# A change to a kernel

A Trainium2 kernel in raw Bass. Each change is traced through the code before it is run; then its result is given, and at the end why.

## The inputs

From the reference program:

~~~python
kernel_name = 'mk_flamingo_gated_d2_seqx_r8_b286d2'
~~~

The reference program's inputs, by name, type and shape:

~~~text
x: float32 [4, 256, 128]
ctx_512: float32 [4, 512, 64]
g_xattn: float32 [2]
g_ffn: float32 [2]
L0_xattn_Wk: float32 [128, 128]
L0_xattn_bk: float32 [128]
L0_xattn_Wq: float32 [128, 128]
L0_xattn_bq: float32 [128]
L0_xattn_Wv: float32 [128, 128]
L0_xattn_bv: float32 [128]
L0_xattn_Wck: float32 [64, 128]
L0_xattn_bck: float32 [128]
L0_xattn_Wcq: float32 [128, 128]
L0_xattn_bcq: float32 [128]
L0_xattn_Wcv: float32 [64, 128]
L0_xattn_bcv: float32 [128]
L0_xattn_Wp: float32 [128, 128]
L0_xattn_bp: float32 [128]
L0_ffn_gate_w: float32 [8, 128]
L0_ffn_wi_gate: float32 [8, 512, 128]
L0_ffn_wi_up: float32 [8, 512, 128]
L0_ffn_wo: float32 [8, 128, 512]
L1_xattn_Wq: float32 [128, 128]
L1_xattn_bq: float32 [128]
L1_xattn_Wk: float32 [64, 128]
L1_xattn_bk: float32 [128]
L1_xattn_Wv: float32 [64, 128]
L1_xattn_bv: float32 [128]
L1_ffn_Wg: float32 [8, 128]
L1_ffn_bg: float32 [8]
L1_ffn_w1: float32 [8, 256, 128]
L1_ffn_w2: float32 [8, 128, 128]
~~~

## The kernel

This version passes the check below. Parts that the changes do not touch are left out, as marked.

~~~python
from contextlib import ExitStack
import concourse.bass as bass
from concourse import mybir
F32 = mybir.dt.float32
BF16 = mybir.dt.bfloat16
U32 = mybir.dt.uint32
ALU = mybir.AluOpType
ACT = mybir.ActivationFunctionType
AX = mybir.AxisListType
P = 128
BANK = 512
EPS = 1e-5
# ... lines 13 to 17 left out
def flamingo_gated_kernel(nc, a, out):
    B, S, D = a["x"].shape
    SC, DC = a["ctx_512"].shape[1:]
    H = 16
    HD = D // H
    SCALE = float(HD) ** -0.5
    NT = B * S // P
    QT = S // P
    NC = B * SC // P
    CT = SC // P
    TOK = B * S
# ... lines 29 to 32 left out
    assert D == P and QT == 2 and CT == 4 and NF1 == 1 and NF0 == 4 and E == 8 and HD == 8
    PAIR, PAR = H // 2, 2
    NPROD = len(Q_PART)
    GROUP = 64 // HD
    M_ROW = NPROD
    QW = 2 * S
    KW = S + SC
    XW = QW + KW
    HA = HD + 1
    QUAD = 4
    ZW = 4 * (D + 1)
    NPT = 2 * 3 * QUAD
    P_BATCHES = 3
    S2_BANK, S2_RING = 4, 3
    ctx = ExitStack()
    with ctx:
        def sb(name, shape, dt=F32):
            return ctx.enter_context(nc.sbuf_tensor(name, shape, dt))
        def sem(name):
            return ctx.enter_context(nc.semaphore(name))
# ... lines 53 to 98 left out
        v_aug = sb("v_aug", [P, NT + NC, H, HA])
        N_P_PARTS = P_BATCHES * 3 * XW // (2 * BANK)
        N_P_MORE = NPT - 2 * (2 * XW // BANK) - N_P_PARTS
        p_more = sb("p_more", [P, N_P_MORE * BANK])
        p_slots = [x.rearrange("p (s n) -> p s n", n=BANK)[:, i, :]
# ... lines 104 to 108 left out
        ot_sb = sb("ot_sb", [P, BANK])
        nmax = sb("nmax", [P, 2, QT, PAR, PAIR // 2, 2])
        nmax_r = sb("nmax_r", [P, QT * PAR, PAIR])
        nmax_p = sb("nmax_p", [P, 2, QT * PAR, 3, PAIR], BF16)
        nmax_t = sb("nmax_t", [2 * PAR * 3 * PAIR // 2, 2, S], BF16)
        o_sb = sb("o_sb", [P, 2, 2 * QT, QUAD, HA])
        o_rec = sb("o_rec", [P, 2, 2 * QT, QUAD])
        o_n = sb("o_n", [P, 2, 2 * QT, QUAD, HD])
        y_sb, y_t = h_sb, h_t
# ... lines 118 to 140 left out
        assert 0 < ST_ROWS[2] <= P and SLOTS % 64 == 0
# ... lines 142 to 171 left out
        psum = ctx.enter_context(nc.psum_tensor("psum", [P, 8 * BANK], F32))
        def bank(i, n=1):
            return psum[:, i * BANK:(i + n) * BANK]
# ... lines 175 to 186 left out
        rstd_in = [sem(f"rstd_in{i}") for i in range(4)]
        h_in = [sem(f"h_in{i}") for i in range(4)]
        job_done = sem("job_done")
        job_act = sem("job_act")
        high_act = sem("high_act")
        rest_in = sem("rest_in")
        mid_in = sem("mid_in")
        parts_in = sem("parts_in")
        early_in = sem("early_in")
        self_in = sem("self_in")
        cat_in = [sem(f"cat_in{n}") for n in range(B)]
        s1_full = sem("s1_full")
        s1_free = sem("s1_free")
        split_in = sem("split_in")
        mrow_in = [sem(f"mrow_in{n}") for n in range(2 * B)]
        s2_full = sem("s2_full")
        p_in = sem("p_in")
        masked = sem("masked")
        pv_done = sem("pv_done")
# ... lines 206 to 211 stand in the diff
        yt_full = sem("yt_full")
        yt_act = sem("yt_act")
        yt_dve = sem("yt_dve")
        gw_full = sem("gw_full")
        gw_in = sem("gw_in")
        proj_full = sem("proj_full")
        x1_in = sem("x1_in")
        x3_in = sem("x3_in")
        x4_in = sem("x4_in")
        ht_full = [sem(f"ht_full{i}") for i in range(4)]
        ht_act = [sem(f"ht_act{i}") for i in range(4)]
        ht_dve = [sem(f"ht_dve{i}") for i in range(4)]
        lg_full = [sem(f"lg_full{i}") for i in range(2)]
        gap_in = [sem(f"gap_in{i}") for i in range(2)]
        e_gap_in = [sem(f"e_gap_in{i}") for i in range(2)]
        pick_in = sem("pick_in")
        zeroed = sem("zeroed")
        put_in = sem("put_in")
        back_in = sem("back_in")
# ... lines 231 to 262 left out
            def link(ins):
                count[0] += 1
                ins.then_inc(s, 1)
                eng.wait_ge(s, count[0])
            return link
        assert NC // 4 == B
# ... lines 269 to 285 left out
        def units_of(part):
            first = PP * (part % 2)
            u = [("cross", part, t, pair) for t in range(QT) for pair in range(first, first + PP)]
            u += [("late", part, 1, g) for g in range(first // 2, (first + PP) // 2)]
            return u + [("early", part, 0, first // 4)]
        TURN_LAG = 2
        N1 = len(units_of(0))
        pass1 = []
        for n in range(NPART):
# ... lines 295 to 297 left out
            pass1 += u
        pass1.append(("turn", NPART - 1))
        turn_at = {u[1]: i for i, u in enumerate(pass1) if u[0] == "turn"}
        split_after = {b: max(i for i, u in enumerate(pass1) if u[0] != "turn" and u[1] == b)
                       for b in range(NPART)}
        LEAD = N1 + 7
        def pass1_before(step):
            return min(len(pass1), LEAD + -(-step * (N1 + 1) // (3 * PP)))
        NHEAD = B * H
        def q_cols(kind):
            return kind * S
        def k_cols(kind):
            return kind * S
        NHT = TOK // BANK
        TPH = BANK // P
# ... lines 313 to 319 left out
        O_BANK = 7
        TAKE_AT = 0
# ... lines 322 to 330 left out
        HALF_AFTER = 1
        DN_BANK = [6, 7, 1, 0]
        def taken_after(i):
            return 0 if i < WEIGH_AFTER else min(i, 2 * (i - WEIGH_AFTER) + 1)
        LG_BANK = [6, 0]
        def every(cat, b, r):
            return cat[r:P:GROUP, b]
        def lay_out_q(b):
            for r in range(NPROD):
                yield every(qcat, b, r), parts[:, b, Q_PART[r], 0:QW]
        def lay_out_k(b, first, end):
            for r in range(NPROD):
                yield every(kcat, b, r)[:, :, first:end], parts[:, b, K_PART[r], QW + first:QW + end]
        SPLIT_DVE = 2
        def wait_laid(eng, b):
            eng.wait_ge(cat_in[b], 16 * 2 * NPROD)
            if b == 0:
                eng.wait_ge(self_in, 16 * NPROD)
        NG = NHEAD // QUAD
# ... lines 350 to 363 stand in the diff
            return 6 * (head // 2) + 2 * part + head % 2
        @block.sync
        def _(sp):
            x_in, c_in = a["x"].rearrange("b (t p) d -> p (b t) d", p=P), a["ctx_512"].rearrange("b (t p) d -> p (b t) d", p=P)
            sp.dma_start(x_sb[:, 0:QT, :], x_in[:, 0:QT, :]).then_inc(in_x[0], 16)
            sp.dma_start(c_sb[:, 0:CT, :], c_in[:, 0:CT, :]).then_inc(in_ctx[0], 16)
            for w, name in ((w_q, "Wq"), (w_cq, "Wcq"), (w_k, "Wk")):
                sp.dma_start(w[:, :], a["L0_xattn_" + name]).then_inc(in_wq, 16)
            sp.dma_start(x_sb[:, QT:NT, :], x_in[:, QT:NT, :]).then_inc(in_x[1], 16)
            sp.dma_start(c_sb[:, CT:NC, :], c_in[:, CT:NC, :]).then_inc(in_ctx[1], 16)
            def pad(b):
                for r in (M_ROW, M_ROW + 1):
                    sp.dma_start(every(kcat, b, r), ones_b[:, :]).then_inc(pad_in[b], 16)
                    sp.dma_start(every(qcat, b, r), zeros[:, 0:QW // 2].bitcast(BF16)).then_inc(pad_in[b], 16)
            def lay_out_batch(b):
                sp.wait_ge(parts_in, b + 1)
                for q, k in zip(lay_out_q(b), lay_out_k(b, 0, KW)):
                    for dst, src in (q, k):
                        sp.dma_start(dst, src).then_inc(cat_in[b], 16)
# ... lines 383 to 385 left out
            for dst, src in lay_out_k(0, S, KW):
# ... lines 387 to 391 left out
            for dst, src in lay_out_k(0, 0, S):
# ... lines 393 to 397 left out
            def load_late():
# ... lines 399 to 404 left out
                load(b1_row[:, :], a["L1_xattn_bq"].unsqueeze(0))
                for w, n in ((w1_k, "k"), (w1_v, "v")):
                    load(w[0:DC, :], a["L1_xattn_W" + n])
                    load(w[DC:DC + 1, :], a["L1_xattn_b" + n].unsqueeze(0))
                assert count[0] == N_IN_LATE, count[0]
# ... lines 410 to 415 left out
            for n in range(NPART):
                sp.wait_ge(s1_free, turn_at[n] + 1)
# ... lines 418 to 429 left out
                if n in (2, 3):
                    for rows, w in zero_rows[n - 2:n - 1]:
                        n_each = rows.shape[0] * rows.shape[1] // P // w
                        sp.dma_start(rows.rearrange("r d -> (r d)").rearrange("(p m w) -> p m w", p=P, w=w),
                                     zeros[:, 0:w].unsqueeze(1).to_broadcast([P, n_each, w])).then_inc(zeroed, 16)
                if n == 4:
                    sp.wait_ge(s2_full, 3 * H * 2)
# ... lines 437 to 447 left out
            for e in range(E):
# ... lines 449 to 454 left out
                if e == E - 1:
# ... lines 456 to 458 left out
                    for s in range(NHT):
                        half = slice(s * TPH, (s + 1) * TPH)
# ... lines 461 to 463 left out
            for s in range(NHT):
                sp.wait_ge(x4_in, s + 1)
                sp.dma_start(out_v[:, s * TPH:(s + 1) * TPH, :], x_sb[:, s * TPH:(s + 1) * TPH, :]).then_inc(stored, 16)
            sp.wait_ge(stored, 16 * NHT)
        @block.gpsimd
        def _(pool):
# ... lines 470 to 481 left out
            def rstd_group(i, first, end):
                tiles = slice(first, end)
                pool.wait_ge(stats_in[i], end)
                link(pool.tensor_scalar(ln_rstd[:, tiles], ln_mv[:, tiles, 1], EPS, None, ALU.add))
# ... lines 486 to 510 left out
            link(pool.tensor_scalar(rank_off[:, :], rank_off[:, :], CAPACITY - 0.5, float(TOK), ALU.is_ge, ALU.mult))
            const(pool.tensor_scalar(rank_off[:, :], rank_off[:, :], -1.0, None, ALU.add))
            for k in range(2):
                const(pool.memset(slot_base[:, k, :], float(k * CAPACITY - 1)))
            const(pool.memset(v_aug[:, :, :, HD:HA], 1.0))
# ... lines 516 to 524 left out
            def normalise(n):
                pool.wait_ge(rec_in, n + 1)
                link(pool.tensor_tensor(o_n[:, n % 2].rearrange("p k h d -> p (k h) d"),
                                        o_sb[:, n % 2].rearrange("p k h d -> p (k h) d")[:, :, 0:HD],
                                        o_rec[:, n % 2].rearrange("p k h -> p (k h)").unsqueeze(2)
                                        .to_broadcast([P, 2 * QT * QUAD, HD]), ALU.mult))
                b, at = n // (H // QUAD), n % (H // QUAD) * QUAD * HD
                pool.tensor_tensor(y_sb[:, QT * b:QT * (b + 1), at:at + QUAD * HD],
                                   o_n[:, n % 2, 0:QT].rearrange("p t h d -> p t (h d)"),
                                   o_n[:, n % 2, QT:2 * QT].rearrange("p t h d -> p t (h d)"),
                                   ALU.add).then_inc(y_in, 1)
            def add_bias():
                pool.wait_ge(in_late, 16 * N_IN_LATE)
                pool.wait_ge(tanh_in, 1)
                link(pool.tensor_scalar(bp_g[:, :], b_p[:, :], tanh_g[:, 0:1], None, ALU.mult))
                pool.tensor_tensor(x1_sb[:, :, :], x_sb[:, :, :], bp_g[:, :].unsqueeze(1).to_broadcast([P, NT, D]),
                                   ALU.add).then_inc(xb_in, 1)
            for head in range(NHEAD):
                if head == 5 * QUAD:
                    add_bias()
                pool.wait_ge(p_in, s2_place[unit_of(head, 0)] + 1)
# ... lines 546 to 556 stand in the diff
            for t in range(NT):
                for k in range(2):
                    pool.indirect_dma_start(out=rows_in[0:E * SLOTS, :],
                                            out_offset=bass.IndirectOffsetOnAxis(ap=put_at[:, k, t:t + 1], axis=0),
                                            in_=h_rows[:, t, :], in_offset=None, bounds_check=E * SLOTS - 1,
                                            oob_is_err=False).then_inc(put_out, 16)
            pool.wait_ge(back_in, 2)
            for e in range(E):
                pool.wait_ge(dn_taken[0], e + 1)
                for t in range(NST):
                    m = ST_ROWS[t]
                    pool.indirect_dma_start(out=rows_back[:, :],
                                            out_offset=bass.IndirectOffsetOnAxis(ap=back_at[0:m, e, t:t + 1], axis=0),
                                            in_=eo[0:m, e % 2, t, :], in_offset=None, bounds_check=2 * TOK - 1,
                                            oob_is_err=False).then_inc(eo_out[e % 2], 16)
            rstd(2)
            rstd(3)
        @block.scalar
        def _(act):
            link = linker(act, act_step)
# ... lines 577 to 581 left out
            act.dma_start(w_ck[DC:DC + 1, :], a["L0_xattn_bck"].unsqueeze(0)).then_inc(in_wck, 16)
            for c, name in ((B_Q, "bq"), (B_CQ, "bcq"), (B_K, "bk")):
                act.dma_start(b_rows[c:c + 1, :], a["L0_xattn_" + name].unsqueeze(0)).then_inc(in_wq, 16)
# ... lines 585 to 589 left out
            for j, (kind, i) in enumerate(jobs):
                if j == job_at("k", 0) + 1:
                    load(w_v[:, :], a["L0_xattn_Wv"])
                    load(b_v[DC:DC + 1, :], a["L0_xattn_bv"].unsqueeze(0))
                    load(w_cv[0:DC, :], a["L0_xattn_Wcv"])
                    load(w_cv[DC:DC + 1, :], a["L0_xattn_bcv"].unsqueeze(0))
                    load(gates[:, 0:2], a["g_xattn"].partition_broadcast(P))
                    load(gates[:, 2:4], a["g_ffn"].partition_broadcast(P))
                    assert count[0] == N_IN_W, count[0]
# ... lines 599 to 608 left out
                elif kind == "xt":
                    act.activation(h_t[:, i * S:(i + 1) * S], src[:, 0:S], ACT.Copy).then_inc(job_act, 1)
                elif kind == "bias":
                    act.activation(b_col[:, :], src[:, 0:3], ACT.Copy).then_inc(job_act, 1)
                elif kind == "q":
                    act.wait_ge(job_act, taken_count(job_at("bias", 0)))
                    act.activation(dst[:, 0:S], src[:, 0:S], ACT.Identity, bias=b_col[:, B_Q:B_Q + 1])
                    act.activation(dst[:, S:QW], src[:, S:QW], ACT.Identity,
                                   bias=b_col[:, B_CQ:B_CQ + 1]).then_inc(job_act, 1)
                elif kind == "k":
                    act.activation(dst[:, QW:QW + S], src[:, 0:S], ACT.Identity,
                                   bias=b_col[:, B_K:B_K + 1]).then_inc(job_act, 1)
                elif kind == "v":
                    act.activation(v_aug[:, QT * i:QT * (i + 1), :, 0:HD],
                                   src[:, 0:QT * D].rearrange("p (t h d) -> p t h d", t=QT, h=H),
                                   ACT.Copy).then_inc(job_act, 1)
                elif kind == "cv":
                    act.activation(v_aug[:, NT + CT * i:NT + CT * (i + 1), :, 0:HD],
                                   src.rearrange("p (t h d) -> p t h d", t=CT, h=H), ACT.Copy).then_inc(job_act, 1)
                else:
                    act.activation(dst[:, QW + S:XW], src[:, :], ACT.Copy).then_inc(job_act, 1)
# ... lines 630 to 634 left out
            def take_values(n):
                act.wait_ge(pv_done, n + 1)
                if n >= 1:
                    act.wait_ge(o_full, n)
                act.activation(ot_sb[:, :], bank(O_BANK), ACT.Copy).then_inc(ot_in, 1)
            act.wait_ge(parts_in, B)
            parts_under = {}
            for i in range(N_P_PARTS):
                for n in range(i * 2 * BANK // (3 * XW), ((i + 1) * 2 * BANK - 1) // (3 * XW) + 1):
                    if n not in parts_under.values():
                        parts_under[NPT - N_P_PARTS + i] = n
            def take_sums(n):
                act.wait_ge(o_full, n + 1)
                if n >= 2:
                    act.wait_ge(y_in, n - 1)
                act.activation(o_sb[:, n % 2], s2_bank(ot_place[n]).rearrange("p (k h c) -> p k h c", k=2 * QT, h=QUAD)
                               [:, :, :, 0:HA], ACT.Copy).then_inc(p_in, 1)
            for u in range(3 * NHEAD):
                head, w = 2 * (u // 6) + u % 2, (S + P if u % 6 < 2 else BANK)
                if u in parts_under:
                    wait_laid(act, parts_under[u])
                act.wait_ge(s2_full, u + 1)
                if u >= NPT and u % (3 * QUAD) == 0:
                    act.wait_ge(pv_done, u // (3 * QUAD) - 1)
# ... lines 659 to 672 stand in the diff
                act.wait_ge(ht_full[i], 1)
                act.activation(h_t[:, 0:BANK], bank(0), ACT.Copy).then_inc(ht_act[i], 1)
            def weigh(layer):
                act.wait_ge(gap_in[layer], 1)
                act.activation(e_gap[:, :], gap[:, :], ACT.Exp).then_inc(e_gap_in[layer], 1)
            def take_weights(e, j):
                k = 3 * e + j
                act.wait_ge(tr_full[0], k + 1)
                if e >= 2:
                    act.wait_ge(dn_full[0], e - 1)
                act.activation(w_t[:, e % 2, j, :], bank(k % 2), ACT.Copy).then_inc(wt_in[0], 1)
            def routed_experts():
                def take_down(e):
                    act.wait_ge(dn_full[0], e + 1)
                    if e >= 2:
                        act.wait_ge(eo_out[e % 2], 48 * (e // 2))
                    act.activation(eo[:, e % 2, 0:2], bank(6)[:, 0:2 * D].rearrange("p (t d) -> p t d", t=2), ACT.Copy)
                    act.activation(eo[0:ST_ROWS[2], e % 2, 2], bank(6)[0:ST_ROWS[2], 2 * D:3 * D],
                                   ACT.Copy).then_inc(dn_taken[0], 1)
                for e in range(E):
# ... lines 693 to 745 left out
        def _(dve):
# ... lines 747 to 751 left out
            def halves(s):
                return range(s * TPH, (s + 1) * TPH)
# ... lines 754 to 760 left out
            def normalise(i, s, x):
                dve.wait_ge(rstd_in[i], s + 1)
                for t in range(*groups_of(i)[s]):
                    dve.tensor_scalar(h_sb[:, t, :], x[:, t, :], ln_mv[:, t, 0:1], ln_rstd[:, t:t + 1],
                                      ALU.subtract, ALU.mult).then_inc(h_in[i], 1)
# ... lines 766 to 770 left out
            normalise(0, 0, x_sb)
# ... lines 772 to 776 left out
            def split(b, first, end, last):
                cols = slice(first, end)
                link(dve.tensor_copy(parts[:, b, 0, cols], qk[:, b, cols]))
                ins = dve.tensor_tensor(qk_r[:, b, cols], qk[:, b, cols], parts[:, b, 0, cols], ALU.subtract)
# ... lines 781 to 785 left out
                link(dve.tensor_copy(parts[:, b, 1, cols], qk_r[:, b, cols]))
                ins = dve.tensor_tensor(parts[:, b, 2, cols], qk_r[:, b, cols], parts[:, b, 1, cols], ALU.subtract)
                ins.then_inc(parts_in if last else early_in, 1)
            dve.wait_ge(job_act, taken_count(job_at("ck", 0)))
            split(0, QW + S, XW, False)
            statistics(0, 2, x_sb)
            normalise(0, 1, x_sb)
            dve.wait_ge(job_act, taken_count(job_at("q", 0)))
            split(0, 0, QW, False)
            normalise(0, 2, x_sb)
            dve.wait_ge(job_act, taken_count(job_at("k", 0)))
            split(0, QW, QW + S, True)
            for b in range(1, SPLIT_DVE):
                dve.wait_ge(job_act, taken_count(job_at("ck", b)))
                split(b, 0, XW, True)
            def split_max(n):
                dve.wait_ge(s1_free, split_after[n] + 1)
                whole = nmax[:, n % 2].rearrange("p t r q k -> p (t r) (q k)")
                part = [nmax_p[:, n % 2, :, i, :] for i in range(3)]
                link(dve.tensor_copy(part[0], whole))
                link(dve.tensor_tensor(nmax_r[:, :, :], whole, part[0], ALU.subtract))
                link(dve.tensor_copy(part[1], nmax_r[:, :, :]))
                dve.tensor_tensor(part[2], nmax_r[:, :, :], part[1], ALU.subtract).then_inc(split_in, 1)
            def divide(n):
                dve.wait_ge(p_in, ot_place[n] + 1)
# ... lines 811 to 818 stand in the diff
                src = bank(2 * (i % 2), 2)
                if u[0] == "turn":
                    if u[1] >= 2:
                        dve.wait_ge(mrow_in[u[1] - 2], 16 * PAR)
                    dve.tensor_copy(nmax_t[:, u[1] % 2, :],
                                    src[0:2 * PAR * 3 * PP, 0:S // 2].bitcast(BF16)).then_inc(s1_free, 1)
                else:
                    kind, b, t, g = u
                    n = {"cross": 1, "late": 2, "early": 4}[kind]
                    g %= PP // n
                    dst = nmax[:, b % 2, t, :, :, int(kind == "cross")]
                    dve.tensor_reduce(dst[:, :, n * g:n * (g + 1)],
                                      src.rearrange("p (r q k) -> p r q k", r=PAR, q=n),
                                      AX.X, ALU.max, negate=True).then_inc(s1_free, 1)
                    if i == split_after[b]:
                        split_max(b)
                if i == 1:
                    wait_taken(dve, max(j for j in range(len(jobs)) if job_bank[j] == O_BANK))
# ... lines 837 to 842 stand in the diff
            dve.tensor_copy(gw_t[:, :, :], bank(4)[:, 0:2 * E].rearrange("p (l e) -> p l e", l=2))
            dve.tensor_copy(b1_col[:, :], bank(4)[:, 2 * E:2 * E + 1]).then_inc(gw_in, 1)
            dve.wait_ge(xb_in, 1)
            for s in range(NHT):
                half = x1_sb[:, s * TPH:(s + 1) * TPH, :].rearrange("p t d -> p (t d)")
                dve.wait_ge(proj_full, s + 1)
                dve.scalar_tensor_tensor(out=half, in0=bank(2 + s), scalar=tanh_g[:, 0:1], in1=half,
                                         op0=ALU.mult, op1=ALU.add).then_inc(x1_in, 1)
            def take_ht(i):
                dve.wait_ge(ht_full[i], 2)
                dve.tensor_copy(h_t[:, BANK:TOK], bank(1)).then_inc(ht_dve[i], 1)
            def choose(layer):
                dve.wait_ge(lg_full[layer], 1)
                src = bank(LG_BANK[layer])[:, 0:NT * E].rearrange("p (t e) -> p t e", t=NT)
                if layer == 0:
                    link(dve.tensor_copy(lg[:, :, :], src))
                else:
                    link(dve.tensor_tensor(lg[:, :, :], src, b_g[:, :].unsqueeze(1).to_broadcast([P, NT, E]), ALU.add))
                for t in range(NT):
# ... lines 862 to 868 left out
                link(dve.tensor_tensor(pick[:, :, :, :].rearrange("p k t e -> p (k t) e"),
                                       iota_e[:, :].unsqueeze(1).to_broadcast([P, 2 * NT, E]),
                                       top_f[:, :, :].rearrange("p k t -> p (k t)").unsqueeze(2)
                                       .to_broadcast([P, 2 * NT, E]), ALU.is_equal))
                if layer == 0:
                    dve.tensor_copy(pick_b[:, :, :, :], pick[:, :, :, :]).then_inc(pick_in, 1)
            def weigh(layer):
                dve.wait_ge(e_gap_in[layer], 1)
                link(dve.tensor_scalar(w_top[:, 1, :], e_gap[:, :], 1.0, None, ALU.add))
                link(dve.reciprocal(w_top[:, 0, :], w_top[:, 1, :]))
                link(dve.tensor_tensor(w_top[:, 1, :], w_top[:, 0, :], e_gap[:, :], ALU.mult))
            def combine():
                link(dve.tensor_tensor(pick[:, :, :, :].rearrange("p k t e -> p (k t) e"),
                                       pick[:, :, :, :].rearrange("p k t e -> p (k t) e"),
                                       w_top[:, :, :].rearrange("p k t -> p (k t)").unsqueeze(2)
                                       .to_broadcast([P, 2 * NT, E]), ALU.mult))
                link(dve.tensor_tensor(comb[:, :, :], pick[:, 0, :, :], pick[:, 1, :, :], ALU.add))
            def flat(x):
                return x[:, :, :].rearrange("p k t -> p (k t)")
            def route():
                link(dve.scalar_tensor_tensor(out=flat(slot_base), in0=flat(top_f), scalar=float(SLOTS),
                                              in1=flat(slot_base), op0=ALU.mult, op1=ALU.add))
                dve.wait_ge(count_full, 1)
                link(dve.tensor_tensor(chosen[:, :, :, :].rearrange("p k t e -> p (k t e)"),
                                       bank(7)[:, 0:2 * NT * E],
                                       pick[:, :, :, :].rearrange("p k t e -> p (k t e)"), ALU.mult))
                link(dve.tensor_reduce(flat(cnt), chosen[:, :, :, :].rearrange("p k t e -> p (k t) e"),
                                       AX.X, ALU.add))
                dve.tensor_scalar(flat(valid), flat(cnt), float(CAPACITY) + 0.5, None, ALU.is_le)
                link(dve.tensor_tensor(flat(slot), flat(slot_base), flat(cnt), ALU.add))
                link(dve.scalar_tensor_tensor(out=flat(put_f), in0=flat(valid), scalar=-FAR, in1=flat(slot),
                                              op0=ALU.mult, op1=ALU.add))
                link(dve.tensor_scalar(flat(put_f), flat(put_f), FAR, None, ALU.add))
                dve.tensor_copy(flat(put_at), flat(put_f)).then_inc(put_in, 1)
                weigh(0)
                link(dve.tensor_tensor(flat(w_top), flat(w_top), flat(valid), ALU.mult))
                link(dve.tensor_scalar(flat(w_top), flat(w_top), tanh_g[:, 2:3], None, ALU.mult))
            def ways_back():
                for e in range(E):
                    dve.wait_ge(xs_in[e], 16 * 2)
                for rows, tiles in ((slice(0, P), slice(0, 2)), (slice(0, ST_ROWS[2]), slice(2, NST))):
                    number = xs[rows, :, tiles, D]
                    f, n = back_f[rows, :, tiles], tiles.stop - tiles.start
                    link(dve.tensor_scalar(f, number, 0.0, FAR, ALU.is_equal, ALU.mult))
                    link(dve.tensor_tensor(f, f, number, ALU.add))
                    link(dve.tensor_tensor(f, f, rank_off[rows, tiles].unsqueeze(1)
                                           .to_broadcast([rows.stop, E, n]), ALU.add))
                    dve.tensor_copy(back_at[rows, :, tiles], f).then_inc(back_in, 1)
            def routed_experts():
# ... lines 918 to 921 left out
                for e in range(E):
                    for f in range(NF0):
# ... lines 924 to 927 left out
                        dve.tensor_tensor(hh[:, e % 2, f, 0:SLOTS], bank(3 + 2 * (i % 2))[:, 0:SLOTS],
                                          sg[:, i % 2, 0:SLOTS], ALU.mult).then_inc(hh_in[0], 1)
# ... lines 930 to 933 left out
                for s in range(NHT):
                    dve.wait_ge(got_in[s], 16 * 2)
                    for t in halves(s):
                        ins = dve.scalar_tensor_tensor(out=x_sb[:, t, :], in0=got[:, 0, t, :],
                                                       scalar=w_top[:, 0, t:t + 1], in1=x1_sb[:, t, :],
                                                       op0=ALU.mult, op1=ALU.add)
                    link(ins)
                    for t in halves(s):
                        ins = dve.scalar_tensor_tensor(out=x_sb[:, t, :], in0=got[:, 1, t, :],
                                                       scalar=w_top[:, 1, t:t + 1], in1=x_sb[:, t, :],
                                                       op0=ALU.mult, op1=ALU.add)
                    link(ins)
                    statistics(2, s, x_sb)
            def dense_experts():
                def take_down(n):
# ... lines 949 to 952 left out
                    for t in range(TPH):
                        src, dst = bank(DN_BANK[n % 4])[:, t * P:(t + 1) * P], acc[:, s * TPH + t, :]
                        weight = comb[:, s * TPH + t, e:e + 1]
                        if e == 0:
                            ins = dve.tensor_scalar(dst, src, weight, None, ALU.mult)
                        else:
                            ins = dve.scalar_tensor_tensor(out=dst, in0=src, scalar=weight, in1=dst,
                                                           op0=ALU.mult, op1=ALU.add)
                    ins.then_inc(dn_taken[1], 1)
                    if e == E - 1:
                        dve.wait_ge(dn_taken[1], n + 1)
                        half = slice(s * TPH, (s + 1) * TPH)
                        whole = "p t d -> p (t d)"
                        dve.scalar_tensor_tensor(out=x_sb[:, half, :].rearrange(whole),
                                                 in0=acc[:, half, :].rearrange(whole), scalar=tanh_g[:, 3:4],
                                                 in1=x1_sb[:, half, :].rearrange(whole),
                                                 op0=ALU.mult, op1=ALU.add).then_inc(x4_in, 1)
                for i in range(len(UNITS1)):
# ... lines 971 to 973 left out
                    dve.tensor_tensor(hh[:, i % 2, 0, :], bank(3 + 2 * (i % 2)), sg[:, i % 2, :],
                                      ALU.mult).then_inc(hh_in[1], 1)
                    if i == HALF_AFTER - 1:
                        normalise(3, 1, x1_sb)
# ... lines 978 to 990 left out
            for s in range(NHT):
                normalise(1, s, x1_sb)
# ... lines 993 to 996 left out
            for s in range(NHT):
                normalise(2, s, x_sb)
# ... lines 999 to 1002 left out
            def add_values(t):
                dve.wait_ge(o1_full, t + 1)
                dve.scalar_tensor_tensor(out=x1_sb[:, t, :], in0=bank(4 + t % 2)[:, 0:D], scalar=s1_rec[:, t:t + 1],
                                         in1=x_sb[:, t, :], op0=ALU.mult, op1=ALU.add).then_inc(x3_in, 1)
                if t % TPH == TPH - 1:
                    dve.wait_ge(x3_in, t + 1)
                    statistics(3, t // TPH, x1_sb)
            max1(0)
            for t in range(NT):
# ... lines 1012 to 1017 left out
                link(dve.reciprocal(s1_rec[:, t:t + 1], s1_sum[:, t:t + 1]))
                link(dve.tensor_tensor(s1_rec[:, t:t + 1], s1_rec[:, t:t + 1], tanh_g[:, 1:2], ALU.mult))
                if t >= 1:
                    add_values(t - 1)
                if t == NT - 2:
                    normalise(3, 0, x1_sb)
# ... lines 1024 to 1026 left out
        def _(pe):
            pe.wait_ge(consts, 1)
            def project(j):
# ... lines 1030 to 1034 left out
                if kind == "xt":
                    for t in range(QT * i, QT * i + QT):
                        pe.wait_ge(h_in[0], t + 1)
                        ins = pe.transpose(dst[:, (t % QT) * P:(t % QT + 1) * P], h_sb[:, t, :], ident[:, :])
                elif kind == "ct":
# ... lines 1040 to 1042 left out
                elif kind == "bias":
                    pe.wait_ge(perm_in, 5)
                    ins = pe.transpose(dst[:, 0:3], b_perm[:, :], ident[0:3, 0:3])
                elif kind == "q":
                    wait_taken(pe, job_at("xt", i))
                    for c in range(2):
                        ins = pe.matmul(dst[:, c * S:(c + 1) * S], w_perm[:, c, :],
                                        h_t[:, i * S:(i + 1) * S], start=True, stop=True)
                elif kind == "k":
                    ins = pe.matmul(dst[:, 0:S], w_perm[:, 2, :],
                                    h_t[:, i * S:(i + 1) * S], start=True, stop=True)
                elif kind == "ck":
# ... lines 1055 to 1060 left out
                elif kind == "v":
                    if i == 0:
                        pe.wait_ge(in_w, 16 * N_IN_W)
                    for t in range(QT):
                        tok = (QT * i + t) * P
# ... lines 1066 to 1077 left out
            def pass1_unit(i):
                u = pass1[i]
                if i >= 2:
                    pe.wait_ge(s1_free, i - 1)
                first = 2 * (i % 2)
                if u[0] == "turn":
                    pe.wait_ge(split_in, u[1] + 1)
                    for t in range(QT):
# ... lines 1086 to 1090 left out
                kind, part, t, g = u
                b = part // 2
# ... lines 1093 to 1095 left out
                if kind == "late" and part == 0:
                    pe.wait_ge(self_in, 16 * NPROD)
                heads = {"cross": 1, "late": 2, "early": 4}[kind]
                if kind != "cross":
                    for par in range(PAR):
                        dst, w = bank(first + par), BANK // heads
                        for n in range(heads):
                            pe.matmul(dst[:, (n + 1) * w - P:(n + 1) * w], ident_b[:, :], mask_b[:, :],
                                      start=(n == 0), stop=False, skip_group_check=True)
                for n in range(heads):
                    for par in range(PAR):
                        half = slice(64 * par, 64 * par + 64)
                        q, k = qcat[half, b, heads * g + n], kcat[half, b, heads * g + n]
                        dst = bank(first + par)
                        if kind == "cross":
                            ins = pe.matmul(dst, q[:, S + t * P:S + (t + 1) * P], k[:, S:KW], start=True, stop=True)
                        elif kind == "late":
                            ins = pe.matmul(dst[:, n * S:(n + 1) * S], q[:, P:S], k[:, 0:S], start=False, stop=True,
# ... lines 1114 to 1117 left out
                ins.then_inc(s1_full, 1)
            def scores2(step):
                pair, part = step // 3, step % 3
                b, g = pair // PAIR, pair % PAIR
                place = s2_place[2 * step + 1]
                if place >= S2_RING:
                    pe.wait_ge(p_in, place - S2_RING + 1)
                if g % PP == 0 and part == 0:
                    pe.wait_ge(mrow_in[pair // PP], 16 * PAR)
                for c in range(2):
                    for par in range(PAR):
                        half = slice(64 * par, 64 * par + 64)
                        dst, q, k = s2_bank(s2_place[2 * step + par]), qcat[half, b, g], kcat[half, b, g]
                        if part > 0:
                            key = S + (2 * (part - 1) + c) * P
                            ins = pe.matmul(dst[:, c * S:(c + 1) * S], k[:, key:key + P], q[:, S:QW],
                                            start=True, stop=True)
                        elif c == 0:
                            ins = pe.matmul(dst[:, 0:S], k[:, 0:P], q[:, 0:S], start=True, stop=True)
                        else:
# ... lines 1138 to 1171 stand in the diff
            ROUNDS = 2 + CT
            wait_taken(pe, max(j for j in range(N_FIRST) if job_bank[j] < 4))
            done = 0
            while done < pass1_before(0):
                if done == 2:
                    pe.wait_ge(consts, N_CONSTS)
                pass1_unit(done)
                if done < N_TO_MIX:
                    project(N_FIRST + done)
                done += 1
# ... lines 1182 to 1209 stand in the diff
                pe.wait_ge([yt_act, yt_dve][s], 1)
                for t in range(TPH):
                    tok = (s * TPH + t) * P
                    ins = pe.matmul(bank(2 + s)[:, t * P:(t + 1) * P], y_t[:, tok:tok + P], w_p[:, :],
                                    start=True, stop=True)
                ins.then_inc(proj_full, 1)
            def transpose_half(i, s):
                for t in range(TPH):
                    pe.wait_ge(h_in[i], s * TPH + t + 1)
                    ins = pe.transpose(bank(s)[:, t * P:(t + 1) * P], h_sb[:, s * TPH + t, :], ident[:, :])
                ins.then_inc(ht_full[i], 1)
            def transpose_h(i):
                for s in range(NHT):
                    transpose_half(i, s)
            def router(layer):
                pe.wait_ge(gw_in, 1)
                for t in range(NT):
                    pe.wait_ge((ht_act if t < TPH else ht_dve)[1 + 2 * layer], 1)
                    ins = pe.matmul(bank(LG_BANK[layer])[:, t * E:(t + 1) * E], h_t[:, t * P:(t + 1) * P], gw_t[:, layer, :],
# ... lines 1229 to 1279 left out
            def dense_experts():
                transpose_half(3, 0)
                def go_down(n):
# ... lines 1283 to 1286 left out
                    for t in range(TPH):
# ... lines 1288 to 1290 left out
                for i, (s, e) in enumerate(UNITS1):
# ... lines 1292 to 1304 left out
                    elif i == HALF_AFTER + 1:
                        for n in range(i):
                            go_down(n)
                    elif i > HALF_AFTER + 1:
# ... lines 1309 to 1351 left out
            def scores1(t):
                pe.wait_ge(q1_act, t // TPH + 1)
                if t >= 2:
                    pe.wait_ge(p1_in, t - 1)
                b = t // QT
                pe.matmul(bank(t % 2), q1_t[:, t // TPH, t % TPH * P:(t % TPH + 1) * P], k1_t[:, b * SC:(b + 1) * SC],
                          start=True, stop=True).then_inc(sc1_full, 1)
            def values1(t):
# ... lines 1360 to 1364 left out
                for c in range(CT):
                    ins = pe.matmul(bank(4 + t % 2)[:, 0:D], p1_t[:, t % 2, c * P:(c + 1) * P], v1[:, CT * (t // QT) + c, :],
# ... lines 1367 to 1403 left out
~~~

## The check

Each version is built for the chip and then run in the instruction-level simulator with its race detector on. The run must end, and the outputs must be finite and agree with the reference within bounds. A version can fail by a data race, a semaphore race, a deadlock, NaN or inf, wrong values, a read of memory that it has not written, or a refusal by the build. The simulator fills memory that was never written with NaN and refuses most reads of bytes that still belong to an earlier tile.

## Change 1, to the kernel above

~~~diff
--- before.py
+++ after.py
@@ -206,6 +206,8 @@
         ot_in = sem("ot_in")
         o_full = sem("o_full")
         o_clear = sem("o_clear")
+        o_taken = sem("o_taken")
+        y_tail = sem("y_tail")
         rec_in = sem("rec_in")
         y_in = sem("y_in")
         xb_in = sem("xb_in")
@@ -350,14 +352,19 @@
         STEPS = 3 * QUAD // 2
         TURN_AT = 1
         ROUNDS_AT = ((), (0, 1), (2,), (3,), (4,), (5,))
+        TAIL = NG - 5
+        assert pass1_before(STEPS * (TAIL + 2)) == len(pass1)
+        TURN_BANK = 3
+        O_BANKS = (O_BANK, 2)
+        def o_bank(n):
+            return O_BANKS[max(n - TAIL, 0) % 2]
         s2_place, ot_place = {}, {}
         for step in range(STEPS * (NG + 1)):
             if step < STEPS * NG:
                 for par in range(PAR):
                     s2_place[2 * step + par] = len(s2_place) + len(ot_place)
-            if step % STEPS == TURN_AT and step >= 2 * STEPS:
+            if step % STEPS == TURN_AT and 2 * STEPS <= step < (TAIL + 2) * STEPS:
                 ot_place[step // STEPS - 2] = len(s2_place) + len(ot_place)
-        ot_place[NG - 1] = len(s2_place) + len(ot_place)
         def s2_bank(place):
             return bank(S2_BANK + place % S2_RING)
         def unit_of(head, part):
@@ -546,11 +553,8 @@
                 diag = p_slots[unit_of(head, 0) % NPT].rearrange("p (c q) -> p c q", q=P)[:, 0:3:2, :]
                 pool.affine_select(out=diag, in_=diag, pattern=[[0, 2], [1, P]], compare_op=ALU.is_ge, fill=0.0,
                                    base=0, channel_multiplier=-1).then_inc(masked, 1)
-                if head % QUAD == QUAD - 1 and head >= 3 * QUAD:
+                if head % QUAD == QUAD - 1 and 3 * QUAD <= head < (TAIL + 3) * QUAD:
                     normalise(head // QUAD - 3)
-            normalise(NHEAD // QUAD - 3)
-            normalise(NHEAD // QUAD - 2)
-            normalise(NHEAD // QUAD - 1)
             rstd(1)
             pool.wait_ge(zeroed, 16 * N_ZERO)
             pool.wait_ge(put_in, 1)
@@ -659,14 +663,10 @@
                 act.activation(p_slots[u % NPT][:, 0:w], s2_bank(s2_place[u])[:, 0:w], ACT.Exp,
                                scale=SCALE).then_inc(p_in, 1)
                 n, k = u // (3 * QUAD), u % (3 * QUAD)
-                if k == TAKE_AT and n >= 2:
+                if k == TAKE_AT and 2 <= n < TAIL + 2:
                     take_values(n - 2)
-                if k == 2 * TURN_AT + 1 and n >= 2:
+                if k == 2 * TURN_AT + 1 and 2 <= n < TAIL + 2:
                     take_sums(n - 2)
-            take_values(NG - 2)
-            take_sums(NG - 2)
-            take_values(NG - 1)
-            take_sums(NG - 1)
             act.wait_ge(yt_full, 1)
             act.activation(y_t[:, 0:BANK], bank(0), ACT.Copy).then_inc(yt_act, 1)
             def take_ht(i):
@@ -811,8 +811,9 @@
                 dve.reciprocal(o_rec[:, n % 2].rearrange("p k h -> p (k h)"),
                                o_sb[:, n % 2].rearrange("p k h d -> p (k h) d")[:, :, HD]).then_inc(rec_in, 1)
             sums_after = {}
-            for n in range(NHEAD // QUAD):
-                at = min(pass1_before(STEPS * (n + 2) + TURN_AT) + 1, len(pass1) - 1)
+            for n in range(TAIL):
+                at = pass1_before(STEPS * (n + 2) + TURN_AT) + 1
+                assert at < len(pass1)
                 sums_after.setdefault(at, []).append(n)
             for i, u in enumerate(pass1):
                 dve.wait_ge(s1_full, i + 1)
@@ -837,6 +838,26 @@
                     dve.memset(bank(O_BANK), 0.0).then_inc(o_clear, 1)
                 for n in sums_after.get(i, ()):
                     divide(n)
+            def take_values(n):
+                dve.wait_ge(pv_done, n + 1)
+                dve.wait_ge(o_full, n)
+                dve.tensor_copy(ot_sb[:, :], bank(o_bank(n))).then_inc(ot_in, 1)
+            def divide_last(n):
+                dve.wait_ge(o_full, n + 1)
+                dve.wait_ge(y_in, min(n - 1, TAIL))
+                turned = bank(TURN_BANK).rearrange("p (k h c) -> p k h c", k=2 * QT, h=QUAD)
+                link(dve.reciprocal(o_rec[:, n % 2], turned[:, :, :, HD]))
+                link(dve.tensor_tensor(o_n[:, n % 2], turned[:, :, :, 0:HD],
+                                       o_rec[:, n % 2].unsqueeze(3).to_broadcast([P, 2 * QT, QUAD, HD]), ALU.mult))
+                b, at = n // (H // QUAD), n % (H // QUAD) * QUAD * HD
+                dve.tensor_tensor(y_sb[:, QT * b:QT * (b + 1), at:at + QUAD * HD],
+                                  o_n[:, n % 2, 0:QT].rearrange("p t h d -> p t (h d)"),
+                                  o_n[:, n % 2, QT:2 * QT].rearrange("p t h d -> p t (h d)"),
+                                  ALU.add).then_inc(y_tail, 1)
+            dve.memset(bank(O_BANKS[1]), 0.0).then_inc(o_clear, 1)
+            for n in range(TAIL, NG):
+                take_values(n)
+                divide_last(n)
             dve.wait_ge(yt_full, 2)
             dve.tensor_copy(y_t[:, BANK:TOK], bank(1)).then_inc(yt_dve, 1)
             dve.wait_ge(gw_full, 1)
@@ -1138,34 +1159,45 @@
                             ins = pe.matmul(dst[:, S:S + P], k[:, P:S], q[:, P:S], start=True, stop=True)
                         if c == 1:
                             ins.then_inc(s2_full, 1)
-            def values(n, r):
+            def values(n, r, heads=range(QUAD)):
+                part = 0 if r < 2 else 1 + (r - 2) // 2
                 if r == 0:
-                    if n >= 1:
+                    if n <= TAIL:
                         pe.wait_ge(ot_in, n)
                     else:
-                        pe.wait_ge(o_clear, 1)
-                    pe.wait_ge(masked, QUAD * (n + 1))
-                if r == 2:
+                        pe.wait_ge(ot_in, n - 1)
+                    pe.wait_ge(o_clear, 1 + int(n > TAIL))
+                    pe.wait_ge(masked, QUAD * n + heads[-1] + 1)
+                if n == NG - 1:
+                    pe.wait_ge(p_in, s2_place[unit_of(QUAD * n + heads[-1], part)] + 1)
+                elif r == 2:
                     pe.wait_ge(p_in, s2_place[3 * QUAD * (n + 1) - 1] + 1)
-                for j in range(QUAD):
+                for j in heads:
                     head = QUAD * n + j
                     b, h = head // H, head % H
+                    p = p_slots[unit_of(head, part) % NPT]
                     if r < 2:
-                        p = p_slots[unit_of(head, 0) % NPT][:, (0 if r == 0 else S):(S if r == 0 else S + P)]
+                        p = p[:, (0 if r == 0 else S):(S if r == 0 else S + P)]
                         cols, v = slice(r * P, S), QT * b + r
                     else:
                         c = r - 2
-                        p = p_slots[unit_of(head, 1 + c // 2) % NPT][:, (c % 2) * S:(c % 2 + 1) * S]
+                        p = p[:, (c % 2) * S:(c % 2 + 1) * S]
                         cols, v = slice(S, 2 * S), NT + CT * b + c
-                    ins = pe.matmul(bank(O_BANK)[32 * j:32 * j + HA, cols], v_aug[:, v, h, :], p,
+                    ins = pe.matmul(bank(o_bank(n))[32 * j:32 * j + HA, cols], v_aug[:, v, h, :], p,
                                     start=r in (0, 2), stop=r in (1, ROUNDS - 1), skip_group_check=True)
-                if r == ROUNDS - 1:
+                if r == ROUNDS - 1 and heads[-1] == QUAD - 1:
                     ins.then_inc(pv_done, 1)
             def turn_values(n):
                 pe.wait_ge(ot_in, n + 1)
-                if ot_place[n] >= S2_RING:
-                    pe.wait_ge(p_in, ot_place[n] - S2_RING + 1)
-                dst = s2_bank(ot_place[n])
+                if n < TAIL:
+                    if ot_place[n] >= S2_RING:
+                        pe.wait_ge(p_in, ot_place[n] - S2_RING + 1)
+                    dst = s2_bank(ot_place[n])
+                else:
+                    pe.wait_ge(s1_free, len(pass1))
+                    if n > TAIL:
+                        pe.wait_ge(y_tail, n - TAIL)
+                    dst = bank(TURN_BANK)
                 for k in range(2 * QT):
                     ins = pe.transpose(dst[:, k * P:(k + 1) * P], ot_sb[:, k * P:(k + 1) * P], ident[:, :])
                 ins.then_inc(o_full, 1)
@@ -1182,28 +1214,35 @@
             for j in range(N_FIRST + done, len(jobs)):
                 project(j)
             wait_taken(pe, len(jobs) - 1)
-            for step in range(STEPS * (NG + 1)):
+            for step in range(STEPS * NG):
                 n, k = step // STEPS, step % STEPS
                 while done < pass1_before(step):
                     pass1_unit(done)
                     done += 1
-                if n < NG:
-                    scores2(step)
+                scores2(step)
                 if n >= 2 and k == TURN_AT:
                     turn_values(n - 2)
                 if n >= 1:
                     for r in ROUNDS_AT[k]:
                         values(n - 1, r)
+            for r in range(ROUNDS):
+                values(NG - 1, r, range(0, 2))
+            turn_values(NG - 2)
+            for r in range(ROUNDS):
+                values(NG - 1, r, range(2, QUAD))
             turn_values(NG - 1)
             pe.wait_ge(in_late, 16 * N_IN_LATE)
-            pe.wait_ge(p_in, ot_place[NG - 1] + 1)
+            pe.wait_ge(p_in, len(s2_place) + len(ot_place))
             for layer in range(2):
                 pe.transpose(bank(4)[:, layer * E:(layer + 1) * E], gw_rows[:, layer, :], ident[0:E, 0:E])
             pe.transpose(bank(4)[:, 2 * E:2 * E + 1], b1_row[:, :], ident[0:1, 0:1]).then_inc(gw_full, 1)
             pe.wait_ge(s1_free, len(pass1))
             for s in range(NHT):
                 for t in range(TPH):
-                    pe.wait_ge(y_in, H // QUAD * ((s * TPH + t) // QT + 1))
+                    ready = H // QUAD * ((s * TPH + t) // QT + 1)
+                    pe.wait_ge(y_in, min(ready, TAIL))
+                    if ready > TAIL:
+                        pe.wait_ge(y_tail, ready - TAIL)
                     ins = pe.transpose(bank(s)[:, t * P:(t + 1) * P], y_sb[:, s * TPH + t, :], ident[:, :])
                 ins.then_inc(yt_full, 1)
             for s in range(NHT):
~~~

### Trace

**Step 1. Hunks in order.**
- Semaphores: adds `o_taken` (no printed use) and `y_tail`.
- Schedule: adds `TAIL = NG - 5`, an assert, `TURN_BANK = 3`, `O_BANKS = (7, 2)` and `o_bank`. `ot_place` now stops before step `(TAIL+2)*STEPS`, and its last entry is gone.
- Pool: `normalise` is bounded, and the three trailing calls are removed.
- ACT: `take_values` and `take_sums` are bounded, and the four trailing calls are removed.
- DVE: `sums_after` covers `range(TAIL)`. New are `take_values`, `divide_last` and a memset of bank 2, touching `ot_sb`, `o_rec`, `o_n`, `y_sb`, `ot_in`, `y_tail` and `o_clear`.
- PE `values`: takes a `heads` argument, new waits and `o_bank(n)`.
- PE `turn_values`: bank 3 for `n >= TAIL`.
- PE main loop: shorter, with the last group split in two halves. The final `p_in` count and the `y_in`/`y_tail` waits are new.

**Step 2. Sizes.** `h_t[:, BANK:TOK]` from one bank gives TOK = 1024. QT = 2 makes S = 256, so B = 4, H = 16, NHEAD = 64, NG = 16 and TAIL = 11. `units_of` yields 8 + 2 + 1 = 11, and eight parts with one turn each give 96 entries. LEAD = 18, and 3*PP = 12 = N1+1, so `pass1_before(step)` = min(96, 18+step). The new assert compares 18+78 = 96 with 96 and holds. In `sums_after`, `at` = 32+6n, which is 92 at n = 10. That is below 96, so the second assert holds too.

**Step 3. Do places and `p_in` still agree?** `ot_place` is set at steps 13, 19, ..., 73, so n = 0..10. ACT takes sums at u = 12n+3 for n = 2..12, also 0..10, just after the exp of the same step. That is placement order. There are 192 exps plus 11 sums, or 203 places. PE waits `len(s2_place) + len(ot_place)` = 203 before it writes bank 4, so all readers of the ring are finished. No printed use of `ot_place[n]` goes beyond n = 10: `divide`, `take_sums` and the first branch of `turn_values` are all bounded.

**Step 4. Pool's share.** The condition admits heads 15, 19, ..., 55, which normalises 0..10. `y_in` ends at 11. `rec_in` is raised 11 times by `divide` and waited up to 11. The removed trailing calls take their own `rec_in` waits with them. ACT's largest `y_in` wait is 9.

**Step 5. Two engines raise `ot_in`: a semaphore race?** ACT raises it to 11. DVE's first raise comes in `take_values(11)`, after `dve.wait_ge(o_full, n)` with n = 11. The eleventh `o_full` comes from `turn_values(10)`, which had waited `ot_in >= 11`. ACT's increments therefore all precede DVE's, and value 12 has only one meaning. That chain also orders the rewrite of `ot_sb`. `o_clear` has two increments, both from DVE in order, and only groups after TAIL wait for 2.

**Step 6. Bank 2.** Could the memset hit live data? Unit 95 is a turn with first bank 2, and DVE waits `s1_full >= 96` before reading it. The memset follows that read on DVE's strict FIFO queue, a read then a write, so the Trainium skill's stale read-after-write hazard is not the case here. PE next writes bank 2 in `values(12, 0)`, after `o_clear >= 2`. DVE later reads the rows the matmuls leave untouched, zeroed by the memset. `pv_done >= 13` passes through PE's `o_clear` wait, so that read is ordered.

**Step 7. Alternation of the accumulators.** Groups 11..15 use banks 7, 2, 7, 2, 7. Group 11 waits `ot_in >= 11`, so group 10 has been copied. Group 13 waits 12 (group 11 copied), group 14 waits 13 (group 12) and group 15 waits 14 (group 13). Each wait names the earlier user of its own bank. While DVE copies group 14 from bank 2, PE writes group 15 to bank 7, which is no conflict.

**Step 8. The split of group 15.** With heads 0 and 1, r = 0 waits `masked >= 62` and `p_in` past unit 181. r = 2 uses part 1 and waits past unit 183; r = 4 uses part 2 and waits past unit 185. The second half reaches head 63: units 187, 189 and 191. Those parts equal the old `1 + c // 2`. Does the late `start=True` of heads 2 and 3 clear bits of heads 0 and 1? The Trainium skill's PSUM page makes the zero region bank × written quadrants. Head j owns partitions 32j onward, so the sums survive. Within a quadrant, r = 2 starts new columns after r = 1 has finished. `pv_done` is raised only on the second half's last matmul, and the skill says matmuls complete in program order.

**Step 9. Bank 3.** `turn_values(11)` runs at step 79 after `s1_free >= 96`, so the last pass-1 reader is done. Turns 12..15 wait `y_tail` 1..4. DVE raises `y_tail` on the add that follows the linked multiply, hence after both reads of `turned`. `divide_last` waits `o_full >= n+1`.

**Step 10. Operands of `divide_last`.** `turned[:, :, :, HD]` is [P,4,4], matching `o_rec[:, n % 2]`. The multiply is [P,4,4,8], three free dimensions, matching the three 3-D patterns. It has only one PSUM input, so the PSUM page's rule on inputs is kept. Reciprocal to multiply and multiply to add are both linked. Slot reuse: n = 11 waits `y_in >= 10`, so normalise 9 has left slot 1. n = 12 waits 11, freeing slot 0. Later reuse is DVE after DVE, with the PE `y_tail` chain between.

**Step 11. Can the new chain close a cycle?** DVE waits in `divide(10)` at i = 92, whose turn PE issued at step 73, before the units of step 75, so that wait ends. At step 78 PE completes pass 1. At step 79 it needs `ot_in >= 12`, which DVE gives after the memset and `pv_done >= 12` from step 77. `y_in >= 11` comes from Pool at head 55, unit 163, step 81, while `divide_last(12)` starts after the turn of step 85. At the tail, turn 14 needs copy 14. That copy needs `pv_done` 15 (step 95) and `o_full` 14 (step 91), both earlier. Turn 15 needs `y_tail` 4 from `divide_last(14)`, which needs turn 14. ACT at u = 180 needs `pv_done` 14 from step 89. No cycle appears.

**Step 12. Consumers of `y_sb`.** `ready` is 4, 8, 12 or 16, giving `y_in` at 4, 8, 11, 11 and `y_tail` at 1 and 5. DVE gives exactly five increments, n = 11..15. Tiles 4 and 5 need group 11 from DVE and get it. The projection then writes banks 2 and 3 after `yt_full` is met, past `y_tail >= 5`, so every read of those banks is over. Reuse of `h_sb` by normalise 1 follows `proj_full`, which covers Pool's writes too.

**Step 13. Weighing.** No fault was found. The riskiest new access is the reuse of pass-1 banks 2 and 3, closed by `pe.wait_ge(o_clear, 1 + int(n > TAIL))`, `pe.wait_ge(s1_free, len(pass1))` and `pe.wait_ge(y_tail, n - TAIL)`. Left-out lines could still name something removed, but nothing printed does. The forecast is a pass.

Verdict before the run: it passes the check (chance of passing: 90 in 100).

### Result

The version failed with a data race.

~~~text
RaceCondition: Single-core race (core 0)
WRITE(psum) without proper synchronization with prior op READ(psum) which is DVE instruction #186, but this WRITE is only synchronized with DVE instructions through #185.
Prior Instruction I-1870 : DVE TensorCopy wait:S[mrow_in5]>=32 out=[dt.bfloat16@nmax_t_set+256:[[512, 48], [1, 256]]] in=[dt.bfloat16@psum_set+2048:[[8192, 48], [1, 256]]]  update:S[s1_free]++1
Current Instruction I-1871 : DVE Memset out=[dt.float32@psum_set+1024:[[4096, 128], [1, 512]]] mode=Const constant=0  update:S[o_clear]++1
~~~

## Trying a fix

The message names two DVE instructions. The prior one, I-1870, is the last pass-1 turn: unit 95 copies columns from psum_set+2048 in bf16, byte 4096, into `nmax_t` and raises `s1_free`. The current one, I-1871, is the added `dve.memset(bank(O_BANKS[1]), 0.0)`, which starts at fp32 element 1024, also byte 4096, so both touch bank 2. PE waits `s1_free >= 94` before unit 95, and DVE inherits that through `s1_full`; the read of unit 95 itself is not covered. Step 6 relied on DVE queue order, which the detector does not accept. The memset must wait for the 96th `s1_free`. A wait directly before it supplies this; waits on PE come after the memset. The tail's other DVE reuses already pass through `link`, `o_full` or `y_tail`.

~~~diff
--- before.py
+++ after.py
@@ -855,4 +855,5 @@
                                   o_n[:, n % 2, QT:2 * QT].rearrange("p t h d -> p t (h d)"),
                                   ALU.add).then_inc(y_tail, 1)
+            dve.wait_ge(s1_free, len(pass1))
             dve.memset(bank(O_BANKS[1]), 0.0).then_inc(o_clear, 1)
             for n in range(TAIL, NG):
~~~

All 96 increments of `s1_free` come from DVE instructions issued before the wait, so it must end and adds no cycle. It orders the memset after the copy of unit 95 and every earlier pass-1 read. No count or allocation changes. Recounting `ot_in`, both `o_clear` increments, `y_tail` and the slots of `o_n` and `o_rec` shows no second race. The remaining risk is a tail fault that this early stop hid, or an alias in left-out lines. Chance of passing: 88 in 100.

The patched version passed the check.

The pass confirms the missing wait and shows no second fault behind it; the patched version was not run on a chip. It cures the fault: the added wait counts the copy's own increment. It gives up only the freedom to issue the memset before that copy completes. One phrase needs correcting: "already pass through `link`, `o_full` or `y_tail`" leaves out `dve.wait_ge(y_in, min(n - 1, TAIL))`, which frees the `o_rec` and `o_n` slots for groups 11 and 12.

## Why change 1 failed

The check's own message supplies the deciding rule: a write after a read needs synchronization even within DVE. Before the change no DVE write followed a pass-1 read of bank 2. PE was its next writer, in the projection, after `pe.wait_ge(s1_free, len(pass1))`.

For a chip the matter is unclear, not run. The Trainium skill's PSUM page calls the VectorE queue strict FIFO. Its Vector engine page describes a drain, yet says a next instruction that is not held starts earlier. The stale cases measured there are reads after writes; they do not settle a write after a read.

The trace in hindsight. Step 6 found the exact pair and cleared it wrongly: "The memset follows that read on DVE's strict FIFO queue, a read then a write". It took issue order for completion order, and took the skill's measured read-after-write hazard as if it excused the reverse order. The printed code hinted that the DVE queue's order does not stand for completion: `link` follows each linked instruction with `eng.wait_ge(s, count[0])`, and `dve.wait_ge(x3_in, t + 1)` stands between `add_values`'s write and `statistics` on the same engine. Asking which wait before the memset counts the `s1_free` increment of item 95 gives none.

Step 13 repeats the error. Its `pe.wait_ge(s1_free, len(pass1))` guards PE's writes to bank 3, and its `o_clear` wait guards PE's writes after the memset. Neither orders the memset after the copy. The counts of 96 items and 203 places, and the turns at steps 79, 85 and 91, hold on a recount.

To carry over. When a raw kernel gains an instruction that overwrites bytes its own engine has read, in PSUM or SBUF, look for a wait or an explicit drain before the write that orders it after that read's completion; queue order alone did not satisfy this check.
